# Rescheduling of the third rotary unit in the cross-attention stage: its add on VectorE and its high-half copy on ScalarE

A Trainium2 kernel in raw Bass, reviewed for correctness before it was run.

## The reference

~~~python
import numpy as np
import jax
import jax.numpy as jnp
def _softmax(x, axis=-1):
    return jax.nn.softmax(x, axis=axis)
def _gelu(x):
    return jax.nn.gelu(x, approximate=True)
def _silu(x):
    return jax.nn.silu(x)
def _sigmoid(x):
    return jax.nn.sigmoid(x)
def _layernorm(x, axis=-1, eps=1e-05):
    m = jnp.mean(x, axis=axis, keepdims=True)
    v = jnp.var(x, axis=axis, keepdims=True)
    return (x - m) / jnp.sqrt(v + eps)
def _scatter_add(tgt, idx, src, axis=0):
    return tgt.at[idx].add(src)
def _segment_sum(src, seg, n):
    return jax.ops.segment_sum(src, seg, n)
kernel_name = 'mk_decoder_preln_d1_seqx_r2_e99ebe'
def setup_inputs(seed: int=0):
    np.random.seed(seed)
    _w = jnp.asarray
    def _rec_inputs():
        import jax
        import jax.numpy as jnp
        _rk = jax.random.key(seed)
        x = 7.22e-05 + 1 * jax.random.normal(jax.random.fold_in(_rk, 1), (16, 256, 512), jnp.float32)
        _lenS = 256 - jax.random.randint(jax.random.fold_in(_rk, 7), (16,), 0, max(1, 256 // 4) + 1, jnp.int32)
        _lenS2 = 256 - jax.random.randint(jax.random.fold_in(_rk, 8), (16,), 0, max(1, 256 // 4) + 1, jnp.int32)
        _ctx_1024P = jax.random.normal(jax.random.fold_in(_rk, 11), (16, 16, 512), jnp.float32)
        _ctx_1024c = jax.random.dirichlet(jax.random.fold_in(_rk, 511), 0.3 * jnp.ones((16,), jnp.float32), (16, 256))
        _ctx_1024t = jnp.einsum('bsk,bkd->bsd', _ctx_1024c, _ctx_1024P)
        _ctx_1024t = _ctx_1024t * jax.lax.rsqrt(jnp.mean(jnp.square(_ctx_1024t)) + 1e-12) * 0.953939
        ctx_1024 = 4.13588e-05 + 0.999923 * (_ctx_1024t + 0.3 * jax.random.normal(jax.random.fold_in(_rk, 611), (16, 256, 512), jnp.float32))
        return (x, ctx_1024)
    x, ctx_1024 = _rec_inputs()
    def _L0_attn_setup():
        import jax, jax.numpy as jnp
        import numpy as np
        D_MODEL = 512
        N_HEADS = 16
        D_HEAD = D_MODEL // N_HEADS
        EPS_LN = 1e-05
        EPS_GATE = 1e-05
        EPS_DEN = 1e-05
        def _linear(x, w, b):
            return jnp.einsum('btd,od->bto', x, w) + b
        key = jax.random.key(seed)
        ks = jax.random.split(key, 4)
        B, T, D = (1, 1024, D_MODEL)
        x = jax.random.normal(ks[0], (B, T, D), dtype=jnp.float32)
        s = 1.0 / np.sqrt(D)
        qkv_w = jax.random.normal(ks[1], (3 * D, D), dtype=jnp.float32) * s
        gate_w = jax.random.normal(ks[2], (D, D), dtype=jnp.float32) * s
        proj_w = jax.random.normal(ks[3], (D, D), dtype=jnp.float32) * s
        return {'x': x, 'ln_g': jnp.ones((D,), jnp.float32), 'ln_b': jnp.zeros((D,), jnp.float32), 'qkv_w': qkv_w, 'qkv_b': jnp.zeros((3 * D,), jnp.float32), 'gate_w': gate_w, 'gate_b': jnp.zeros((D,), jnp.float32), 'proj_w': proj_w, 'proj_b': jnp.zeros((D,), jnp.float32)}
    _L0_attn_all = _L0_attn_setup()
    _L0_attn_in = {k: v for k, v in _L0_attn_all.items() if k in ('ln_g', 'ln_b', 'qkv_w', 'qkv_b', 'gate_w', 'gate_b', 'proj_w', 'proj_b')}
    del _L0_attn_all
    def _L0_xattn_setup():
        import jax, jax.numpy as jnp
        import numpy as np
        NUM_HEADS = 16
        ROPE_BASE = 10000.0
        def _apply_rope(x):
            b, h, l, d = x.shape
            half = d // 2
            inv_freq = 1.0 / ROPE_BASE ** (jnp.arange(0, half, dtype=jnp.float32) * 2.0 / d)
            t = jnp.arange(l, dtype=jnp.float32)
            freqs = t[:, None] * inv_freq[None, :]
            cos = jnp.repeat(jnp.cos(freqs), 2, axis=-1)
            sin = jnp.repeat(jnp.sin(freqs), 2, axis=-1)
            x1 = x[..., ::2]
            x2 = x[..., 1::2]
            rot = jnp.stack([-x2, x1], axis=-1).reshape(x.shape)
            return x * cos + rot * sin
        key = jax.random.key(seed)
        ks = jax.random.split(key, 8)
        B, L, D = (4, 1024, 512)
        inp = {'q': jax.random.normal(ks[0], (B, L, D), dtype=jnp.float32), 'k': jax.random.normal(ks[1], (B, L, D), dtype=jnp.float32), 'v': jax.random.normal(ks[2], (B, L, D), dtype=jnp.float32), 'Wq': jax.random.normal(ks[3], (D, D), dtype=jnp.float32) * 0.02, 'bq': jnp.zeros((D,), dtype=jnp.float32), 'Wk': jax.random.normal(ks[4], (D, D), dtype=jnp.float32) * 0.02, 'bk': jnp.zeros((D,), dtype=jnp.float32), 'Wv': jax.random.normal(ks[5], (D, D), dtype=jnp.float32) * 0.02, 'bv': jnp.zeros((D,), dtype=jnp.float32), 'Wo': jax.random.normal(ks[6], (D, D), dtype=jnp.float32) * 0.02, 'bo': jnp.zeros((D,), dtype=jnp.float32)}
        return inp
    _L0_xattn_all = _L0_xattn_setup()
    _L0_xattn_in = {k: v for k, v in _L0_xattn_all.items() if k in ('Wq', 'bq', 'Wk', 'bk', 'Wv', 'bv', 'Wo', 'bo')}
    del _L0_xattn_all
    def _L0_ffn_setup():
        import jax, jax.numpy as jnp
        import numpy as np
        QMAX = 127.0
        def _ste_round(v):
            return v + jax.lax.stop_gradient(jnp.round(v) - v)
        def _act_fake_quant(x, clip_factor):
            scale = jax.nn.sigmoid(clip_factor) * jnp.max(jnp.abs(x)) / QMAX
            return jnp.clip(_ste_round(x / scale), -QMAX - 1.0, QMAX) * scale
        def _weight_fake_quant(w):
            scale = jnp.max(jnp.abs(w), axis=1, keepdims=True) / QMAX
            return jnp.clip(_ste_round(w / scale), -QMAX - 1.0, QMAX) * scale
        key = jax.random.key(seed)
        k1, k2, k3, k4 = jax.random.split(key, 4)
        B, S, H, I = (8, 4096, 512, 1408)
        return {'x': jax.random.normal(k1, (B, S, H), dtype=jnp.float32), 'clip_x': jnp.full((1,), 4.0, dtype=jnp.float32), 'clip_down': jnp.full((1,), 4.0, dtype=jnp.float32), 'w_gate': jax.random.normal(k2, (I, H), dtype=jnp.float32) * 0.02, 'w_up': jax.random.normal(k3, (I, H), dtype=jnp.float32) * 0.02, 'w_down': jax.random.normal(k4, (H, I), dtype=jnp.float32) * 0.02}
    _L0_ffn_all = _L0_ffn_setup()
    _L0_ffn_in = {k: v for k, v in _L0_ffn_all.items() if k in ('clip_x', 'clip_down', 'w_gate', 'w_up', 'w_down')}
    del _L0_ffn_all
    return {'x': x, 'ctx_1024': ctx_1024, 'L0_attn_ln_g': _L0_attn_in['ln_g'], 'L0_attn_ln_b': _L0_attn_in['ln_b'], 'L0_attn_qkv_w': _L0_attn_in['qkv_w'], 'L0_attn_qkv_b': _L0_attn_in['qkv_b'], 'L0_attn_gate_w': _L0_attn_in['gate_w'], 'L0_attn_gate_b': _L0_attn_in['gate_b'], 'L0_attn_proj_w': _L0_attn_in['proj_w'], 'L0_attn_proj_b': _L0_attn_in['proj_b'], 'L0_xattn_Wq': _L0_xattn_in['Wq'], 'L0_xattn_bq': _L0_xattn_in['bq'], 'L0_xattn_Wk': _L0_xattn_in['Wk'], 'L0_xattn_bk': _L0_xattn_in['bk'], 'L0_xattn_Wv': _L0_xattn_in['Wv'], 'L0_xattn_bv': _L0_xattn_in['bv'], 'L0_xattn_Wo': _L0_xattn_in['Wo'], 'L0_xattn_bo': _L0_xattn_in['bo'], 'L0_ffn_clip_x': _L0_ffn_in['clip_x'], 'L0_ffn_clip_down': _L0_ffn_in['clip_down'], 'L0_ffn_w_gate': _L0_ffn_in['w_gate'], 'L0_ffn_w_up': _L0_ffn_in['w_up'], 'L0_ffn_w_down': _L0_ffn_in['w_down']}
def reference(x, ctx_1024, L0_attn_ln_g, L0_attn_ln_b, L0_attn_qkv_w, L0_attn_qkv_b, L0_attn_gate_w, L0_attn_gate_b, L0_attn_proj_w, L0_attn_proj_b, L0_xattn_Wq, L0_xattn_bq, L0_xattn_Wk, L0_xattn_bk, L0_xattn_Wv, L0_xattn_bv, L0_xattn_Wo, L0_xattn_bo, L0_ffn_clip_x, L0_ffn_clip_down, L0_ffn_w_gate, L0_ffn_w_up, L0_ffn_w_down):
    import jax
    import jax.numpy as jnp
    def _L0_attn_ref(x, ln_g, ln_b, qkv_w, qkv_b, gate_w, gate_b, proj_w, proj_b):
        import jax, jax.numpy as jnp
        import numpy as np
        D_MODEL = 512
        N_HEADS = 16
        D_HEAD = D_MODEL // N_HEADS
        EPS_LN = 1e-05
        EPS_GATE = 1e-05
        EPS_DEN = 1e-05
        def _linear(x, w, b):
            return jnp.einsum('btd,od->bto', x, w) + b
        B, T, D = x.shape
        H, Dh = (N_HEADS, D_HEAD)
        mu = jnp.mean(x, axis=-1, keepdims=True)
        var = jnp.mean((x - mu) ** 2, axis=-1, keepdims=True)
        x_norm = (x - mu) / jnp.sqrt(var + EPS_LN) * ln_g + ln_b
        qkv = _linear(x_norm, qkv_w, qkv_b)
        q, k, v = jnp.split(qkv, 3, axis=-1)
        gate_sig = jax.nn.sigmoid(_linear(x, gate_w, gate_b))
        gate_norm = gate_sig / (jnp.mean(gate_sig, axis=-1, keepdims=True) + EPS_GATE)
        q = q * gate_norm
        k = k * gate_norm
        def heads(t):
            return t.reshape(B, T, H, Dh).transpose(0, 2, 1, 3)
        q, k, v = (heads(q).astype(jnp.float32), heads(k).astype(jnp.float32), heads(v).astype(jnp.float32))
        q = jax.nn.elu(q) + 1.0
        k = jax.nn.elu(k) + 1.0
        kv = jnp.einsum('bhtd,bhtm->bhtdm', k, v)
        kv_cum = jnp.cumsum(kv, axis=2)
        out_num = jnp.einsum('bhtd,bhtdm->bhtm', q, kv_cum)
        k_cum = jnp.cumsum(k, axis=2)
        out_den = jnp.einsum('bhtd,bhtd->bht', q, k_cum)[..., None] + EPS_DEN
        out = out_num / out_den
        out = out.astype(x_norm.dtype).transpose(0, 2, 1, 3).reshape(B, T, D)
        return _linear(out, proj_w, proj_b)
    def _L0_xattn_ref(q, k, v, Wq, bq, Wk, bk, Wv, bv, Wo, bo):
        import jax, jax.numpy as jnp
        import numpy as np
        NUM_HEADS = 16
        ROPE_BASE = 10000.0
        def _apply_rope(x):
            b, h, l, d = x.shape
            half = d // 2
            inv_freq = 1.0 / ROPE_BASE ** (jnp.arange(0, half, dtype=jnp.float32) * 2.0 / d)
            t = jnp.arange(l, dtype=jnp.float32)
            freqs = t[:, None] * inv_freq[None, :]
            cos = jnp.repeat(jnp.cos(freqs), 2, axis=-1)
            sin = jnp.repeat(jnp.sin(freqs), 2, axis=-1)
            x1 = x[..., ::2]
            x2 = x[..., 1::2]
            rot = jnp.stack([-x2, x1], axis=-1).reshape(x.shape)
            return x * cos + rot * sin
        B, L, D = q.shape
        H = NUM_HEADS
        hd = D // H
        def proj(x, W, b):
            y = x @ W.T + b
            return y.reshape(B, L, H, hd).transpose(0, 2, 1, 3)
        qh = _apply_rope(proj(q, Wq, bq))
        kh = _apply_rope(proj(k, Wk, bk))
        vh = proj(v, Wv, bv)
        scores = jnp.einsum('bhld,bhtd->bhlt', qh, kh) / jnp.sqrt(jnp.float32(hd))
        causal_mask = jnp.tril(jnp.ones((L, L), dtype=bool))
        scores = jnp.where(causal_mask, scores, -jnp.inf)
        probs = jax.nn.softmax(scores, axis=-1)
        attn = jnp.einsum('bhlt,bhtd->bhld', probs, vh)
        attn = attn.transpose(0, 2, 1, 3).reshape(B, L, D)
        return attn @ Wo.T + bo
    def _L0_ffn_ref(x, clip_x, clip_down, w_gate, w_up, w_down):
        import jax, jax.numpy as jnp
        import numpy as np
        QMAX = 127.0
        def _ste_round(v):
            return v + jax.lax.stop_gradient(jnp.round(v) - v)
        def _act_fake_quant(x, clip_factor):
            scale = jax.nn.sigmoid(clip_factor) * jnp.max(jnp.abs(x)) / QMAX
            return jnp.clip(_ste_round(x / scale), -QMAX - 1.0, QMAX) * scale
        def _weight_fake_quant(w):
            scale = jnp.max(jnp.abs(w), axis=1, keepdims=True) / QMAX
            return jnp.clip(_ste_round(w / scale), -QMAX - 1.0, QMAX) * scale
        xq = _act_fake_quant(x, clip_x[0])
        gate = jnp.einsum('bsh,ih->bsi', xq, _weight_fake_quant(w_gate))
        up = jnp.einsum('bsh,ih->bsi', xq, _weight_fake_quant(w_up))
        h = _act_fake_quant(jax.nn.silu(gate) * up, clip_down[0])
        return jnp.einsum('bsi,hi->bsh', h, _weight_fake_quant(w_down))
    x = x + _L0_attn_ref(_layernorm(x, axis=-1), L0_attn_ln_g, L0_attn_ln_b, L0_attn_qkv_w, L0_attn_qkv_b, L0_attn_gate_w, L0_attn_gate_b, L0_attn_proj_w, L0_attn_proj_b)
    x = x + _L0_xattn_ref(_layernorm(x, axis=-1), ctx_1024, ctx_1024, L0_xattn_Wq, L0_xattn_bq, L0_xattn_Wk, L0_xattn_bk, L0_xattn_Wv, L0_xattn_bv, L0_xattn_Wo, L0_xattn_bo)
    x = x + _L0_ffn_ref(_layernorm(x, axis=-1), L0_ffn_clip_x, L0_ffn_clip_down, L0_ffn_w_gate, L0_ffn_w_up, L0_ffn_w_down)
    return x
_drawn_inputs = setup_inputs
def setup_inputs(seed=0):
    import zlib
    import numpy as np
    out = dict(_drawn_inputs(seed))
    spreads = {'L0_attn_ln_g': (1.0, 0.2),
     'L0_attn_ln_b': (0.0, 0.1),
     'L0_attn_qkv_b': (0.0, 0.1),
     'L0_attn_gate_b': (0.0, 0.8),
     'L0_attn_proj_b': (0.0, 0.1),
     'L0_xattn_bq': (0.0, 0.8),
     'L0_xattn_bk': (0.0, 0.8),
     'L0_xattn_bv': (0.0, 0.1),
     'L0_xattn_bo': (0.0, 0.1)}
    factors = {'L0_attn_gate_w': 4.49, 'L0_xattn_Wq': 5.824, 'L0_xattn_Wk': 5.716}
    for name, (base, spread) in spreads.items():
        noise = np.random.default_rng([zlib.crc32(name.encode()), seed]).standard_normal(out[name].shape)
        drawn = base * np.exp(spread * noise) if base else spread * noise
        out[name] = jnp.asarray(drawn.astype(out[name].dtype))
    for name, factor in factors.items():
        out[name] = (out[name] * factor).astype(out[name].dtype)
    return out
~~~

## The kernel before

This version passed the check below.

Parts that the change does not touch are left out, as marked.

~~~python
from contextlib import ExitStack
import concourse.bass as bass
from concourse import mybir
F32, F16, BF16 = mybir.dt.float32, mybir.dt.float16, mybir.dt.bfloat16
ALU, ACT, AX = mybir.AluOpType, mybir.ActivationFunctionType, mybir.AxisListType
B, T, D, P = 16, 256, 512, 128
H = 16
HD = D // H
NT = T // P
NK = D // P
NQ = D // P
FF = 1408
NF = FF // P
EPS = 1e-5
WS = 256.0
QMAX = 127.0
ROUND = 12582912.0
FB = 512
NB = B * T // FB
BT = FB // P
NS = NB // 2
HIGH, LOW = 0, 1
GATE, Q1, K1, V1, PROJ = range(5)
Q2, K2, V2, OUT2 = range(5, 9)
BIAS_OF = {GATE: 0, Q1: 1, K1: 2, V1: 3, PROJ: 4, Q2: 5, K2: 6, OUT2: 7}
class Signal:
    def __init__(self, ctx, nc, name, per):
        self.sem, self.per = ctx.enter_context(nc.semaphore(name)), per
# ... lines 29 to 32 left out
def build_prep(nc, io, keep):
# ... lines 34 to 36 left out
    with ExitStack() as ctx:
        sb = lambda n, s, d: ctx.enter_context(nc.sbuf_tensor(n, s, d))
        sem = lambda n: ctx.enter_context(nc.semaphore(n))
# ... lines 40 to 47 left out
        ps = [ctx.enter_context(nc.psum_tensor(f"prep_ps{n}", [P, D], F32)) for n in range(2)]
# ... lines 49 to 123 left out
def build_linear(nc, io, keep):
    W, bias = keep["W"], keep["bias"]
    with ExitStack() as ctx:
        sb = lambda n, s, d: ctx.enter_context(nc.sbuf_tensor("a_" + n, s, d))
        pb = lambda n: ctx.enter_context(nc.psum_tensor("a_" + n, [P, D], F32))
# ... lines 129 to 272 left out
        def _(act):
# ... lines 274 to 292 left out
            def exps(b, u):
# ... lines 294 to 298 left out
                a.activation(relu[:, u % 2, :], gated[:, u % 2, :], ACT.Relu, scale=rgate[:, u % NT:u % NT + 1]).then_inc(relu_ok.sem, 1)
            def highs(b, u):
                kind, t = u // NT, u % NT
                act.wait_ge(*feat_ok.at(b, u + 1))
# ... lines 303 to 327 left out
            def round_(front, ahead, back):
# ... lines 329 to 337 left out
                for q in range(NQ):
# ... lines 339 to 350 left out
                    if front is not None and q < 2:
                        highs(front, q)
                if front is not None:
                    highs(front, 2)
                    highs(front, 3)
            rounds(act, round_)
        @block.vector
# ... lines 358 to 573 left out
def build_cross(nc, io, keep):
    W, bias = keep["W"], keep["bias"]
    scale = 1.0 / float(HD) ** 0.5
    with ExitStack() as ctx:
        sb = lambda n, s, d: ctx.enter_context(nc.sbuf_tensor("c_" + n, s, d))
        pb = lambda n: ctx.enter_context(nc.psum_tensor("c_" + n, [P, D], F32))
# ... lines 580 to 613 left out
        Q, K = 0, 1
        NM0, NM1 = H // 4, H // 2
        NM = NM0 + NM1
# ... lines 617 to 646 left out
                if ahead is not None:
                    if past(ahead):
                        sp.wait_ge(*xn_ok.at(ahead, 0))
                        sp.wait_ge(*stats.at(ahead, 0))
                    sp.dma_start(x[:, :, :], io["x1"][bass.ds(ahead * T, T), :].rearrange("(t p) d -> p t d", p=P)).then_inc(x_in.sem, 16)
                if back is not None and past(back):
                    sp.wait_ge(*xrb_ok.at(back, 0))
                if ahead is not None and past(ahead):
                    sp.wait_ge(*ch_ok.at(ahead, 0))
                    sp.wait_ge(*cl_ok.at(ahead, 0))
                if back is not None:
                    sp.dma_start(xr[:, :, :], io["x1"][bass.ds(back * T, T), :].rearrange("(t p) d -> p t d", p=P)).then_inc(xr_in.sem, 16)
                if ahead is not None:
                    sp.dma_start(con[:, :, :], io["ctxT"][:, bass.ds(ahead * T, T)].rearrange("(k p) t -> p k t", p=P)).then_inc(con_in.sem, 16)
                if back is not None:
                    sp.wait_ge(*x2_ok.at(back, NT))
                    sp.dma_start(io["x2"][bass.ds(back * T, T), :].rearrange("(t p) d -> p t d", p=P), xrb[:, :, :]).then_inc(x2_out.sem, 16)
            rounds(sp, round_)
            sp.wait_ge(*x2_out.at(B, 0))
        @block.gpsimd
        def _(pool):
            g = nc.gpsimd
            def norm_factors(b):
                s = [small[:, n, :] for n in range(4)]
                if past(b):
                    pool.wait_ge(*xn_ok.at(b, 0))
                pool.wait_ge(*moments.at(b, NT))
                g.tensor_tensor(s[0], mv[:, :, 1], keep["eps"][:, :], ALU.add).then_inc(norm.sem, 1)
                pool.wait_ge(*norm.at(b, 1))
                g.tensor_tensor(s[1], s[0], keep["mhalf"][:, 0:NT], ALU.pow).then_inc(norm.sem, 1)
                pool.wait_ge(*norm.at(b, 2))
                g.tensor_tensor(s[2], mv[:, :, 0], s[1], ALU.mult).then_inc(norm.sem, 1)
                pool.wait_ge(*norm.at(b, 3))
                g.tensor_tensor(s[3], s[2], keep["minus"][:, :], ALU.mult).then_inc(norm.sem, 1)
            def norm_low(b, t):
                if past(b):
                    pool.wait_ge(*xt_full.at(b, 0))
                pool.wait_ge(*xnh_ok.at(b, t + 1))
                g.tensor_tensor(xnl[:, t, :], xn[:, t, :], xnh[:, t, :], ALU.subtract).then_inc(xnl_ok.sem, 1)
            def biased_x(b, t):
                if t == 0:
                    pool.wait_ge(*xr_in.at(b, 16))
                    if past(b):
                        pool.wait_ge(*x2_out.at(b, 0))
                        pool.wait_ge(*away_ok.at(b, 0))
                g.tensor_tensor(xrb[:, t, :], xr[:, t, :], bias[:, BIAS_OF[OUT2], :], ALU.add).then_inc(xrb_ok.sem, 1)
            def rotate(b, u):
                t = u % NT
                r, w = raw[:, u % 2, :].rearrange("p (h c) -> p h c", c=HD), turn[:, u % 2, :].rearrange("p (h c) -> p h c", c=HD)
                cos = keep["rope"][:, t, 0, :].unsqueeze(1).broadcast_to([P, H, HD])
                sin = keep["rope"][:, t, 1, :].unsqueeze(1).broadcast_to([P, H, HD])
                pool.wait_ge(*raw_ok.at(b, u + 1))
                if u >= 2 or past(b):
                    pool.wait_ge(*feat_ok.at(b, u - 1))
                for c in range(2):
                    g.tensor_tensor(w[:, :, c::2], r[:, :, 1 - c::2], sin[:, :, c::2], ALU.mult).then_inc(sin_ok.sem, 1)
                pool.wait_ge(*sin_ok.at(b, 2 * u + 2))
                g.tensor_tensor(r, r, cos, ALU.mult).then_inc(cos_ok.sem, 1)
            def lows(b, u):
                kind, t = u // NT, u % NT
                slot = 2 if kind == K else 1
                pool.wait_ge(*high_ok.at(b, u + 1))
                g.tensor_tensor(parts[:, kind, t, :, slot * HD:(slot + 1) * HD], feat[:, u % 2, :].rearrange("p (h c) -> p h c", c=HD),
                                parts[:, kind, t, :, 0:HD], ALU.subtract).then_inc(low_ok.sem, 1)
            def round_(front, ahead, back):
                if front is not None:
                    pool.wait_ge(*ch_ok.at(front, 1))
                    g.tensor_tensor(conT[:, LOW, :, :], con[:, :, :], conT[:, HIGH, :, :], ALU.subtract).then_inc(cl_ok.sem, 1)
                if front is not None:
                    rotate(front, 0)
                    rotate(front, 1)
                if back is not None:
                    biased_x(back, 0)
                if ahead is not None:
                    norm_factors(ahead)
                if front is not None:
                    lows(front, 0)
                    rotate(front, 2)
                if back is not None:
                    biased_x(back, 1)
                if front is not None:
                    lows(front, 1)
                if front is not None:
                    rotate(front, 3)
                    lows(front, 2)
                for q in range(NQ):
                    if front is not None and q == 1:
                        lows(front, 3)
                    if back is not None:
                        if past(back):
                            pool.wait_ge(*out_full.at(back, 0))
                        pool.wait_ge(*oh_ok.at(back, q + 1))
                        g.tensor_tensor(oT[:, LOW, q, :], o[:, q % 2, :], oT[:, HIGH, q, :], ALU.subtract).then_inc(ol_ok.sem, 1)
                    if ahead is not None and q in (0, 1):
                        norm_low(ahead, q)
                if back is not None:
                    s = [smallb[:, n, :] for n in range(4)]
                    fac = keep["factors"]
                    pool.wait_ge(*moments_b.at(back, NT))
                    g.tensor_tensor(s[0], mvb[:, :, 1], keep["eps"][:, :], ALU.add).then_inc(norm_b.sem, 1)
                    g.tensor_tensor(s[2], mvb[:, :, 0], keep["minus"][:, :], ALU.mult).then_inc(norm_b.sem, 1)
                    pool.wait_ge(*norm_b.at(back, 2))
                    g.tensor_tensor(s[1], s[0], keep["mhalf"][:, 0:NT], ALU.pow).then_inc(norm_b.sem, 1)
                    pool.wait_ge(*norm_b.at(back, 3))
                    pool.wait_ge(*far_ok.at(back, NT))
                    g.tensor_tensor(s[3], far_x[:, :], s[1], ALU.mult).then_inc(norm_b.sem, 1)
                    g.tensor_tensor(fac[:, bass.ds(back, 1), 0:NT], s[1].unsqueeze(1), keep["plus"][:, :].unsqueeze(1), ALU.mult).then_inc(norm_b.sem, 1)
                    g.tensor_tensor(fac[:, bass.ds(back, 1), NT:2 * NT], s[2].unsqueeze(1), s[1].unsqueeze(1), ALU.mult).then_inc(norm_b.sem, 1)
                    g.tensor_tensor(fac[:, bass.ds(back, 1), 2 * NT:3 * NT], far_x[:, :].unsqueeze(1), s[1].unsqueeze(1), ALU.mult).then_inc(norm_b.sem, 1)
            rounds(pool, round_)
        @block.scalar
        def _(act):
            a = nc.scalar
            def turned_x(b, t):
                act.wait_ge(*xt_full.at(b, t + 1))
                a.activation(xT[:, t, :, :], pj[t][:, :].bitcast(F16).rearrange("p (k c) -> p k c", c=P), ACT.Copy).then_inc(xT_ok.sem, 1)
            def k_evict(b, n):
                half, t = n // NT, n % NT
                act.wait_ge(*k_turned.at(b, n + 1))
                if past(b) and n == 0:
                    act.wait_ge(*sc_full.at(b, 0))
                a.activation(stack[0:3 * HD, K, half * 8:half * 8 + 8, t * P:(t + 1) * P],
                             tr[1][0:3 * HD, :].bitcast(F16).rearrange("p (h c) -> p h c", c=P), ACT.Copy).then_inc(k_stack.sem, 1)
            def highs(b, u):
                kind, t = u // NT, u % NT
                act.wait_ge(*feat_ok.at(b, u + 1))
                if past(b):
                    act.wait_ge(*q_turned.at(b, 0))
                    act.wait_ge(*k_turned.at(b, 0))
                out = parts[:, kind, t, :, :].rearrange("p h (s c) -> p h s c", c=HD)
                out = out[:, :, 0:3:2, :] if kind == Q else out[:, :, 0:2, :]
                src = feat[:, u % 2, :].rearrange("p (h s c) -> p h s c", s=1, c=HD).broadcast_to([P, H, 2, HD])
                a.activation(out, src, ACT.Copy).then_inc(high_ok.sem, 1)
            def values(b, t):
                act.wait_ge(*pj_full.at(b, 2 * NT + t + 1))
                if past(b):
                    act.wait_ge(*ov_full.at(b, 0))
                a.activation(v[:, t, :], pj[t][:, :], ACT.Copy, scale=1.0 / WS).then_inc(v_ok.sem, 1)
            def norms(b, t):
                act.wait_ge(*norm.at(b, 4))
                if past(b):
                    act.wait_ge(*xnl_ok.at(b, t + 1 - NT))
                    act.wait_ge(*xt_full.at(b, 0))
                a.activation(xn[:, t, :], x[:, t, :], ACT.Identity, bias=small[:, 3, t:t + 1], scale=small[:, 1, t:t + 1]).then_inc(xn_ok.sem, 1)
                act.wait_ge(*xn_ok.at(b, t + 1))
                a.activation(xnh[:, t, :], xn[:, t, :], ACT.Copy).then_inc(xnh_ok.sem, 1)
            def context(b):
                act.wait_ge(*con_in.at(b, 16))
                if past(b):
                    act.wait_ge(*pj_full.at(b, 0))
                a.activation(conT[:, HIGH, :, :], con[:, :, :], ACT.Copy).then_inc(ch_ok.sem, 1)
            def output_high(b, q):
                act.wait_ge(*o_ok.at(b, q + 1))
                if past(b):
                    act.wait_ge(*out_full.at(b, 0))
                a.activation(oT[:, HIGH, q, :], o[:, q % 2, :], ACT.Copy).then_inc(oh_ok.sem, 1)
            def exps(b, h):
                act.wait_ge(*sc_full.at(b, h + 1))
                if past(b) and h == 0:
                    act.wait_ge(*ov_full.at(b, 0))
                a.activation(probs[:, h, :], sc[h % 2][:, 0:3 * P], ACT.Exp, scale=scale).then_inc(probs_ok.sem, 1)
            def round_(front, ahead, back):
                if front is not None:
                    context(front)
                    turned_x(front, 0)
                    turned_x(front, 1)
                for n in range(4):
                    if back is not None:
                        k_evict(back, n)
                if front is not None:
                    highs(front, 0)
                    highs(front, 1)
                if ahead is not None:
                    norms(ahead, 0)
                    norms(ahead, 1)
                if front is not None:
                    highs(front, 2)
                for h in range(H):
                    if back is not None:
                        exps(back, h)
                    if front is not None and h == 12:
                        highs(front, 3)
                    if back is not None and h in (10, 14):
                        output_high(back, (h - 10) // 4)
                if back is not None:
                    output_high(back, 2)
                    output_high(back, 3)
                if front is not None:
                    values(front, 0)
                    values(front, 1)
            rounds(act, round_)
        @block.vector
        def _(dve):
            d = nc.vector
            def moments_of(b):
                dve.wait_ge(*x_in.at(b, 16))
                for t in range(NT):
                    d.bn_stats(st6[:, t, :], x[:, t, :]).then_inc(stats.sem, 1)
                if past(b):
                    dve.wait_ge(*norm.at(b, 0))
                dve.wait_ge(*stats.at(b, NT))
                d.memset(carrier[:, :], 0.0)
                for t in range(NT):
                    d.bn_aggr(mv[:, t, :], st6[:, t, :]).then_inc(moments.sem, 1)
            def biased(b, u):
                dve.wait_ge(*pj_full.at(b, u + 1))
                if u >= 2 or past(b):
                    dve.wait_ge(*feat_ok.at(b, u - 1))
                d.scalar_tensor_tensor(out=raw[:, u % 2, :], in0=pj[u % NT][:, :], scalar=1.0 / WS, in1=bias[:, BIAS_OF[Q2 + u // NT], :],
                                       op0=ALU.mult, op1=ALU.add).then_inc(raw_ok.sem, 1)
            def rotated(b, u):
                dve.wait_ge(*cos_ok.at(b, u + 1))
                if u >= 2 or past(b):
                    dve.wait_ge(*high_ok.at(b, u - 1))
                    dve.wait_ge(*low_ok.at(b, u - 1))
                d.tensor_tensor(feat[:, u % 2, :], raw[:, u % 2, :], turn[:, u % 2, :], ALU.add).then_inc(feat_ok.sem, 1)
            def q_evict(b, n):
                half, t = n // NT, n % NT
                dve.wait_ge(*q_turned.at(b, n + 1))
                if past(b) and n == 0:
                    dve.wait_ge(*sc_full.at(b, 0))
                d.tensor_copy(stack[0:3 * HD, Q, half * 8:half * 8 + 8, t * P:(t + 1) * P],
                              tr[0][0:3 * HD, :].bitcast(F16).rearrange("p (h c) -> p h c", c=P)).then_inc(q_stack.sem, 1)
            def largest(b, m):
                dve.wait_ge(*max_full.at(b, m + 1))
                if past(b) and m == 0:
                    dve.wait_ge(*low_full.at(b, 0))
                if m < NM0:
                    out, src = least[:, 0, 4 * m:4 * m + 4], sc[m % 2][:, :].rearrange("p (h c) -> p h c", c=P)
                else:
                    n = m - NM0
                    out, src = least[:, 1, 2 * n:2 * n + 2], sc[m % 2][:, :].rearrange("p (h c) -> p h c", c=T)
                d.tensor_reduce(out=out, in_=src, axis=AX.X, op=ALU.max, negate=True).then_inc(max_ok.sem, 1)
            def least_evict(b):
                dve.wait_ge(*low_full.at(b, 1))
                src = tr[0][3 * HD:P, 0:T // 2].bitcast(F16).unsqueeze(1).broadcast_to([HD, H // 2, T])
                for half in range(2):
                    d.tensor_copy(stack[3 * HD:P, Q, half * 8:half * 8 + 8, :], src).then_inc(low_stack.sem, 1)
            def normalized(b, q):
                dve.wait_ge(*ov_full.at(b, q + 1))
                if q >= 2 or past(b):
                    dve.wait_ge(*o_ok.at(b, q - 1))
                d.reciprocal(rden[:, q % 2, :], ov[q % 2][:, T:2 * T]).then_inc(rden_ok.sem, 1)
                dve.wait_ge(*rden_ok.at(b, q + 1))
                if q >= 2 or past(b):
                    dve.wait_ge(*oh_ok.at(b, q - 1))
                    dve.wait_ge(*ol_ok.at(b, q - 1))
                d.tensor_tensor(o[:, q % 2, :], ov[q % 2][:, 0:T], rden[:, q % 2, :], ALU.mult).then_inc(o_ok.sem, 1)
            def outermost(b, t):
                dve.wait_ge(*x2_ok.at(b, t + 1))
                d.bn_stats(st6b[:, t, :], xrb[:, t, :]).then_inc(stats_b.sem, 1)
                dve.wait_ge(*stats_b.at(b, t + 1))
                d.memset(carrier[:, :], 0.0)
                d.bn_aggr(mvb[:, t, :], st6b[:, t, :]).then_inc(moments_b.sem, 1)
                dve.wait_ge(*moments_b.at(b, t + 1))
                if t > 0 or past(b):
                    dve.wait_ge(*far_ok.at(b, t))
                d.tensor_scalar(xm[:, :], xrb[:, t, :], mvb[:, t, 0:1], None, ALU.subtract).then_inc(away_ok.sem, 1)
                dve.wait_ge(*away_ok.at(b, t + 1))
                d.tensor_reduce(out=far_x[:, t:t + 1], in_=xm[:, :], axis=AX.X, op=ALU.max,
                                apply_absolute_value=True).then_inc(far_ok.sem, 1)
            def round_(front, ahead, back):
                for n in range(4):
                    if back is not None:
                        q_evict(back, n)
                    if n == 0 and back is not None and past(back):
                        outermost(back - 1, 1)
                    if front is not None and n % 2 == 1:
                        biased(front, n // 2)
                    if n == 2 and ahead is not None:
                        moments_of(ahead)
                for m in range(NM):
                    if back is not None:
                        largest(back, m)
                    if front is not None:
                        if m == 1:
                            rotated(front, 0)
                        if m == 3:
                            rotated(front, 1)
                        if m == 5:
                            biased(front, 2)
                        if m == 8:
                            rotated(front, 2)
                if back is not None:
                    least_evict(back)
                if front is not None:
                    biased(front, 3)
                if back is not None:
                    normalized(back, 0)
                if front is not None:
                    rotated(front, 3)
                if back is not None:
                    for q in range(1, NQ):
                        normalized(back, q)
                    if past(back):
                        dve.wait_ge(*norm_b.at(back, 0))
                    for t in range(NT):
                        dve.wait_ge(*out_full.at(back, t + 1))
                        dve.wait_ge(*xrb_ok.at(back, t + 1))
                        d.scalar_tensor_tensor(out=xrb[:, t, :], in0=tr[t][:, :], scalar=1.0 / WS, in1=xrb[:, t, :],
                                               op0=ALU.mult, op1=ALU.add).then_inc(x2_ok.sem, 1)
                        if t == 0:
                            outermost(back, 0)
            d.memset(least[:, :, :], 0.0).then_inc(zeros.sem, 1)
            rounds(dve, round_)
            outermost(B - 1, 1)
        @block.tensor
        def _(pe):
            mm = nc.tensor.matmul
            def turn_x(b, t):
                if past(b):
                    pe.wait_ge(*v_ok.at(b, t + 1 - NT))
                pe.wait_ge(*xnl_ok.at(b, t + 1))
                out = pj[t][:, :].bitcast(F16)
                for part, src in ((HIGH, xnh), (LOW, xnl)):
                    for k in range(NK):
                        c = (part * NK + k) * P
                        last = nc.tensor.transpose(out[:, c:c + P], src[:, t, k * P:(k + 1) * P], keep["eye16"][:, :])
                last.then_inc(xt_full.sem, 1)
            def project(b, u, k):
                w, t = Q2 + u // NT, u % NT
                if k == 0:
                    if u == NT:
                        pe.wait_ge(*cl_ok.at(b, 1))
                    if u < NT:
                        pe.wait_ge(*xT_ok.at(b, t + 1))
                    else:
                        pe.wait_ge(*raw_ok.at(b, u - NT + 1))
                h, l = (xT[:, t, part * NK + k, :] if w == Q2 else conT[:, part, k, t * P:(t + 1) * P] for part in (HIGH, LOW))
                mm(pj[t][:, :], h, W[:, w, HIGH, k, :], start=(k == 0), stop=False)
                mm(pj[t][:, :], h, W[:, w, LOW, k, :], start=False, stop=False)
                last = mm(pj[t][:, :], l, W[:, w, HIGH, k, :], start=False, stop=(k == NK - 1))
                if k == NK - 1:
                    last.then_inc(pj_full.sem, 1)
            def turn_parts(b, n):
                turns_q, half, t = n % 2 == 0, n // 4, n // 2 % 2
                bank, full, stacked = (tr[0], q_turned, q_stack) if turns_q else (tr[1], k_turned, k_stack)
                if n == 0:
                    pe.wait_ge(*low_ok.at(b, 4))
                if n >= 2:
                    pe.wait_ge(*stacked.at(b, n // 2))
                elif past(b):
                    pe.wait_ge(*x2_ok.at(b, n + 1 - NT))
                out = bank[:, :].bitcast(F16)
                for j in range(8):
                    last = nc.tensor.transpose(out[0:3 * HD, j * P:(j + 1) * P], parts[:, Q if turns_q else K, t, half * 8 + j, :], keep["eye16"][:, :])
                last.then_inc(full.sem, 1)
            def maxima(b, m):
                q, k = stack[0:3 * HD, Q, :, :], stack[0:3 * HD, K, :, :]
                if m == 0:
                    pe.wait_ge(*q_stack.at(b, 4))
                    pe.wait_ge(*k_stack.at(b, 4))
                if m >= 2:
                    pe.wait_ge(*max_ok.at(b, m - 1))
                elif past(b):
                    pe.wait_ge(*probs_ok.at(b, m - 1))
                out = sc[m % 2]
                if m < NM0:
                    mm(out[:, :], keep["eyeb"][:, :], keep["far"][:, 0, :], start=True, stop=False, skip_group_check=True)
                    for j in range(4):
                        h = 4 * m + j
                        last = mm(out[:, j * P:(j + 1) * P], q[:, h, 0:P], k[:, h, 0:P], start=False, stop=True, skip_group_check=True)
                else:
                    mm(out[:, :].rearrange("p (h c) -> p h c", c=T)[:, :, P:T], keep["eyeb"][:, :],
                       keep["far"][:, 0, 0:2 * P].rearrange("p (h c) -> p h c", c=P), start=True, stop=False, skip_group_check=True)
                    for j in range(2):
                        h = 2 * (m - NM0) + j
                        last = mm(out[:, j * T:(j + 1) * T], q[:, h, P:T], k[:, h, :], start=False, stop=True, skip_group_check=True)
                last.then_inc(max_full.sem, 1)
            def turn_least(b):
                pe.wait_ge(*max_ok.at(b, NM))
                pe.wait_ge(*q_stack.at(b, 4))
                for t in range(NT):
                    last = nc.tensor.transpose(tr[0][3 * HD:P, :].bitcast(F16)[:, t * P:(t + 1) * P], least[:, t, :], keep["eye16"][:, :],
                                               tile_position=(0, 3 * HD))
                last.then_inc(low_full.sem, 1)
            def scores(b, h):
                if h % 8 == 0:
                    pe.wait_ge(*low_stack.at(b, h // 8 + 1))
                if h == 0 and not past(b):
                    pe.wait_ge(*picks_in.at(0, 16))
                if h >= 2:
                    pe.wait_ge(*probs_ok.at(b, h - 1))
                else:
                    pe.wait_ge(*max_ok.at(b, NM - 1 + h))
                q, k, out = stack[:, Q, h, :], stack[:, K, h, :], sc[h % 2]
                mm(out[:, :].rearrange("p (n c) -> p n c", c=P)[:, 0:3:2, :], keep["eyeb"][:, :],
                   keep["far"][:, 1, 0:2 * P].rearrange("p (n c) -> p n c", c=P), start=True, stop=False, skip_group_check=True)
                mm(out[:, 0:T], k[:, 0:P], q, start=False, stop=True, skip_group_check=True)
                mm(out[:, T:3 * P], k[:, P:T], q[:, P:T], start=False, stop=True, skip_group_check=True).then_inc(sc_full.sem, 1)
            def weigh(b, q, c):
                if c == 0:
                    pe.wait_ge(*probs_ok.at(b, 4 * q + 4))
                    if q == 0:
                        pe.wait_ge(*v_ok.at(b, NT))
                    if q >= 2 or past(b):
                        pe.wait_ge(*o_ok.at(b, q - 1))
                for t in range(NT):
                    for j in range(4):
                        h = 4 * q + j
                        lhs = v[:, t, h * HD:(h + 1) * HD] if c == 0 else keep["ones"][:, :]
                        rhs = probs[:, h, 0:T] if t == 0 else probs[:, h, T:3 * P]
                        last = mm(ov[q % 2][j * HD:(j + 1) * HD, c + t * P:c + T], lhs, rhs, start=(t == 0), stop=(t == 1),
                                  tile_position=(0, j * HD))
                if c == T:
                    last.then_inc(ov_full.sem, 1)
            def project_out(b, t):
                if t == 0:
                    pe.wait_ge(*ol_ok.at(b, NQ))
                    pe.wait_ge(*low_stack.at(b, 2))
                else:
                    pe.wait_ge(*k_stack.at(b, 4))
                for k in range(NK):
                    h, l = (oT[:, part, k, t * P:(t + 1) * P] for part in (HIGH, LOW))
                    mm(tr[t][:, :], h, W[:, OUT2, HIGH, k, :], start=(k == 0), stop=False)
                    mm(tr[t][:, :], h, W[:, OUT2, LOW, k, :], start=False, stop=False)
                    last = mm(tr[t][:, :], l, W[:, OUT2, HIGH, k, :], start=False, stop=(k == NK - 1))
                last.then_inc(out_full.sem, 1)
            pe.wait_ge(zeros.sem, 1)
            def round_(front, ahead, back):
                if front is not None:
                    turn_x(front, 0)
                    turn_x(front, 1)
                for n in range(8):
                    if back is not None:
                        turn_parts(back, n)
                    if front is not None:
                        project(front, n // 4, n % 4)
                for m in range(NM):
                    if front is not None and m % 3 != 2:
                        n = m // 3 * 2 + m % 3
                        project(front, 2 + n // 4, n % 4)
                    if back is not None:
                        maxima(back, m)
                if back is not None:
                    turn_least(back)
                if front is not None:
                    project(front, 4, 0)
                    project(front, 4, 1)
                for h in range(H):
                    if back is not None:
                        scores(back, h)
                        if h % 4 in (1, 2) and h > 4:
                            weigh(back, h // 4 - 1, 0 if h % 4 == 1 else T)
                if back is not None:
                    weigh(back, 3, 0)
                    weigh(back, 3, T)
                if front is not None:
                    for n in range(2, 8):
                        project(front, 4 + n // 4, n % 4)
                if back is not None:
                    project_out(back, 0)
                    project_out(back, 1)
            rounds(pe, round_)
def block_rounds(round_):
    round_(None, 0, 1)
    for b in range(NB):
        round_(b, b + 1 if b + 1 < NB else None, b % 2)
def build_ffn_weights(nc, io, keep):
    gate_t, up_t, down_t = keep["gate_t"], keep["up_t"], keep["down_t"]
    tiles = [(io["w_gate"], gate_t, n, D) for n in range(NF)] + [(io["w_up"], up_t, n, D) for n in range(NF)]
    tiles += [(io["w_down"], down_t, n, FF) for n in range(NK)]
    N, NL = len(tiles), 8
    with ExitStack() as ctx:
        sb = lambda n, s, d: ctx.enter_context(nc.sbuf_tensor("w_" + n, s, d))
        sem = lambda n: ctx.enter_context(nc.semaphore("w_" + n))
# ... lines 1113 to 1125 left out
        turned = [ctx.enter_context(nc.psum_tensor(f"w_turned{n}", [P, 2048], BF16)) for n in range(2)]
        spread = ctx.enter_context(nc.psum_tensor("w_spread", [P, D], F32))
# ... lines 1128 to 1230 left out
def build_ffn_up(nc, io, keep):
    with ExitStack() as ctx:
        sb = lambda n, s, d: ctx.enter_context(nc.sbuf_tensor("u_" + n, s, d))
        pb = lambda n: ctx.enter_context(nc.psum_tensor("u_" + n, [P, FB], F32))
# ... lines 1235 to 1244 left out
        GROUPS = [(0, 4), (4, 8), (8, NF)]
# ... lines 1246 to 1363 left out
def build_ffn_down(nc, io, keep):
    with ExitStack() as ctx:
        sb = lambda n, s, d: ctx.enter_context(nc.sbuf_tensor("d_" + n, s, d))
        sig = lambda n, per: Signal(ctx, nc, "d_" + n, per)
        sem = lambda n: ctx.enter_context(nc.semaphore("d_" + n))
        GROUPS = [(0, 4), (4, 8), (8, NF)]
        NG = len(GROUPS)
# ... lines 1371 to 1376 left out
        ps = [ctx.enter_context(nc.psum_tensor(f"d_ps{n}", [P, D], F32)) for n in range(4)]
# ... lines 1378 to 1472 left out
def build_ffn(nc, io, keep):
    with ExitStack() as ctx:
        sb = lambda n, s, d: ctx.enter_context(nc.sbuf_tensor(n, s, d))
# ... lines 1476 to 1485 left out
STAGES = (build_linear, build_cross, build_ffn)
def build(nc, io, stages=STAGES):
    with ExitStack() as ctx:
        sb = lambda n, s, d: ctx.enter_context(nc.sbuf_tensor(n, s, d))
        keep = {"factors": sb("factors", [P, B, 3 * NT], F32), "eyeb": sb("eyeb", [P, P], BF16)}
        with ExitStack() as inner:
            sb = lambda n, s, d: inner.enter_context(nc.sbuf_tensor(n, s, d))
# ... lines 1493 to 1545 left out
def program(nc, arrays, stages=STAGES, debug=False):
    import numpy as np
    io = {n: nc.dram_tensor("in_" + n, a.shape, mybir.dt.from_np(np.dtype(a.dtype)), kind="ExternalInput").ap() for n, a in arrays.items()}
    io["w"] = [io[f"w{n}"] for n in range(9)]
    for n in ("x1", "x2"):
        io[n] = nc.dram_tensor(n, (B * T, D), F32, kind="ExternalOutput" if debug else "Internal").ap()
    io["h"] = nc.dram_tensor("hidden", (NS, P, NF, FB), F32, kind="Internal").ap()
    io["out"] = nc.dram_tensor("out", (B * T, D), F32, kind="ExternalOutput").ap()
# ... lines 1554 to 1563 left out
~~~

## The change

In each round of `build_cross`, the front batch's projection and rotary work is interleaved with the back batch's attention. The change lets the first exponentials of the back batch start sooner on ScalarE by moving the high-half copy of unit 2 from before the head loop to after head 2. On VectorE it places unit 2's rotary add after `least_evict`, next to `biased(front, 3)`, so that it sits close to its later consumer. The arithmetic and the buffers are meant to stay as they were.

~~~diff
--- before.py
+++ after.py
@@ -818,15 +818,13 @@
                     highs(front, 1)
                 if ahead is not None:
                     norms(ahead, 0)
                     norms(ahead, 1)
-                if front is not None:
-                    highs(front, 2)
                 for h in range(H):
                     if back is not None:
                         exps(back, h)
-                    if front is not None and h == 12:
-                        highs(front, 3)
+                    if front is not None and h in (2, 12):
+                        highs(front, 2 + h // 12)
                     if back is not None and h in (10, 14):
                         output_high(back, (h - 10) // 4)
                 if back is not None:
                     output_high(back, 2)
@@ -929,8 +927,9 @@
                             rotated(front, 2)
                 if back is not None:
                     least_evict(back)
                 if front is not None:
+                    rotated(front, 2)
                     biased(front, 3)
                 if back is not None:
                     normalized(back, 0)
                 if front is not None:
~~~

## The check

The check is the build for the chip, then a run in the instruction-level simulator with its race detector on. The run must end, and the outputs must be finite and agree with the reference within bounds. The ways it can end:

A. it passes
B. a data race: two accesses to the same memory (SBUF, PSUM or DRAM) that nothing orders, a PSUM bank conflict among them
C. a semaphore race: a wait that different increments can meet, or an increment or clear that is not ordered with a wait and can change what the wait sees
D. deadlock or hang: instructions wait on each other for ever, whether the build finds the cycle, the simulator stops, or the run times out
E. NaN or inf turns up in an output or on the way
F. wrong values: finite, but they differ from the reference by more than the check allows
G. a read of memory that was never written or still holds another tile's data, or an access out of bounds
H. the build refuses the kernel: no space, an operand or instruction that the hardware rules do not allow, or a check of the builder such as low-precision accumulation
I. the chip stops the program with an error

## The review, before the run

**Units and calls per round.** There are four front units. Unit u uses slot u % 2 of `raw`, `turn` and `feat`. The `at(b, n)` body is not shown; its uses read as `per * b + n`, with per = 4 for `feat_ok`.

The old VectorE code calls `rotated(front, 2)` under `if m == 8:`. NM = 4 + 8 = 12, so that branch runs. The change adds `rotated(front, 2)` after `least_evict`, and the hunk keeps the m == 8 call as an unchanged context line. VectorE therefore issues rotated 0, 1, 2, 2, 3, which is five increments of `feat_ok` where every wait assumes four.

**feat, slot 0 (first danger).** Take front = 0. The first `rotated(0, 2)` raises `feat_ok` to 3. ScalarE's `highs(0, 2)` waits `feat_ok.at(0, 3)`, is released, and reads `feat[:, 0, :]`.

The second `rotated(0, 2)` writes `feat[:, 0, :]` again. Its waits are `cos_ok` >= 3, `high_ok.at(b, u - 1)` = 1 and `low_ok` >= 1, all met before the first call. It does not wait for `high_ok` >= 3 or `low_ok` >= 3. Nothing orders this write against the ScalarE read.

GpSimd's `lows(0, 2)` reads the same slot after `high_ok` >= 3 and has no order against the second write unless ScalarE supplies one. The rewritten values are equal, but the accesses still conflict by address. With back = None in this round, the two adds stand next to each other on VectorE and ScalarE has no exponentials in the way.

**feat, slot 1.** The second call raises `feat_ok` to 4. `highs(0, 3)` waits `feat_ok.at(0, 4)`, so it passes before `rotated(0, 3)` has written slot 1. That write waits for `cos_ok` >= 4, `high_ok` >= 2 and `low_ok` >= 2. The read and the write are unordered, and the read can take unit 1's query features as key features.

**Later rounds.** After round 0 the count is 5. `highs(1, 0)` waits for 4 + 1 = 5, already met, so it may run before `rotated(1, 0)`. The surplus grows by one each round. Without a race report, the key and query parts would be wrong and the output would differ.

**Semaphore race.** All `feat_ok` increments come from VectorE in program order, so value 4 always belongs to the second call. The wait is met by the wrong instruction, but not by an ambiguous one.

**Deadlock.** Surplus increments only loosen `wait_ge`. The ScalarE move holds up: `exps(back, 0..2)` need `sc_full`, hence `least_evict`, which follows the m == 8 add on VectorE. `highs(front, 2)` at h == 2 thus finds `feat_ok` raised. `rotated(front, 3)` needs `cos_ok` at 4 and `high_ok` and `low_ok` at 2, and `highs(front, 0)` and `highs(front, 1)` still come before the head loop. No cycle was found.

**Other places checked.**
- `2 + h // 12` gives 2 at h = 2 and 3 at h = 12, so each high copy runs once and `high_ok` still counts four per round.
- `parts` is read by `turn_parts` in the following round after `low_ok.at(b, 4)`; moving a copy within the round keeps that order.
- `raw` and `turn` slot 0 are only read by the extra add. The next `biased` into that slot comes after `rotated(front, 3)` on VectorE, whose wait for `cos_ok` at 4 rests on the `raw_ok` of `biased(front, 3)`, issued after the extra add; GpSimd's next `rotate` there waits for the `raw_ok` of that next `biased`.
- PSUM: `sc`, `pj`, `tr` and `ov` keep their writers, readers and waits. The extra add uses SBUF only.
- Shapes, dtypes and space are unchanged, so the build has nothing new to refuse. Slot 1 was written by unit 1, so a stale read is finite and initialised.

The Trainium skill's page "Trainium Architecture — The Big Picture" says that engines run their own streams and synchronise only through semaphores. Queue position on VectorE therefore gives ScalarE no protection.

**Least trusted place:** the added `rotated(front, 2)` beside the surviving m == 8 call, with its effect on `feat` and `feat_ok`. The race detector should stop the first front round before values are compared.

Chances: A 2%, B 87%, C 3%, D 2%, E 1%, F 4%, G 0.5%, H 0.3%, I 0.2%.

Forecast: B.

## The result

The version failed with a data race.

~~~text
RaceCondition: Single-core race (core 0)
WRITE(c_feat) without proper synchronization with prior op WRITE(c_feat) which is DVE instruction #956, but this WRITE is only synchronized with DVE instructions through #955.
Prior Instruction I-4195 : DVE TensorTensor wait:S[c_low_ok]>=1 out=[dt.float32@c_feat_set:[[1024, 128], [1, 512]]] in=[dt.float32@c_raw_set:[[1024, 128], [1, 512]], dt.float32@c_turn_set:[[1024, 128], [1, 512]]] op=AluOpType.add  update:S[c_feat_ok]++1
Current Instruction I-4199 : DVE TensorTensor wait:S[c_low_ok]>=1 out=[dt.float32@c_feat_set:[[1024, 128], [1, 512]]] in=[dt.float32@c_raw_set:[[1024, 128], [1, 512]], dt.float32@c_turn_set:[[1024, 128], [1, 512]]] op=AluOpType.add  update:S[c_feat_ok]++1
~~~

## The repair

A later version passed the same check. Against the failing version:

~~~diff
--- before.py
+++ after.py
@@ -917,20 +917,18 @@
                     if back is not None:
                         largest(back, m)
                     if front is not None:
                         if m == 1:
                             rotated(front, 0)
                         if m == 3:
                             rotated(front, 1)
                         if m == 5:
                             biased(front, 2)
-                        if m == 8:
-                            rotated(front, 2)
                 if back is not None:
                     least_evict(back)
                 if front is not None:
                     rotated(front, 2)
                     biased(front, 3)
                 if back is not None:
                     normalized(back, 0)
                 if front is not None:
                     rotated(front, 3)
~~~

## Why

**The fault.** The change adds `rotated(front, 2)` after `least_evict(back)`, but the call under `if m == 8:` stays. NM = H // 4 + H // 2 = 12, so that branch runs in every round with a front. VectorE then issues unit 2's add twice: into the same slot, `feat[:, 0, :]`, with the same waits.

**How the message comes about.**
- `rotated(b, u)` waits `low_ok.at(b, u - 1)` and `high_ok.at(b, u - 1)` when `u >= 2`. Both printed instructions are a TensorTensor add from `c_raw` and `c_turn` to `c_feat` with `wait:S[c_low_ok]>=1`.
- A value of 1 fits b = 0, u = 2. Unit 3 of batch 0 would ask for 2, and units 0 and 1 of batch 0 do not wait on `low_ok` if `past(0)` is false, as its name suggests. So I-4195 and I-4199 are the two calls of `rotated(0, 2)`.
- In a sound schedule, `rotated(0, 2)` is ordered after the previous writer of its slot, `rotated(0, 0)`. It waits for `high_ok` >= 1, and `highs(0, 0)` itself waited for `feat_ok` >= 1.
- For the second call, the previous writer of the slot is the first call. A wait that needs the third `feat_ok` increment, such as `high_ok` >= 3, would order the two. The second call asks again for `cos_ok` >= 3, `high_ok` >= 1 and `low_ok` >= 1, and all of these were met before the first call wrote.

Hence the current write is "only synchronized with DVE instructions through #955", while the first call is #956. #955 would fit `biased(0, 2)`: `cos_ok` >= 3 comes from `rotate(0, 2)`, which waited for that op's `raw_ok`. The numbering scheme is not printed, so this last match is a reading.

**Further damage, not run.** Each round with a front gains a fifth `feat_ok` increment against waits written for four. `highs(0, 3)` waits for 4, which the second call reaches before `rotated(0, 3)` writes slot 1. If `per` is 4 for `feat_ok`, the surplus grows by one each round.

**The repair.** Deleting `if m == 8:` and `rotated(front, 2)` under it is the whole repair. The add is then issued once, after `least_evict(back)`, and `rotated` runs for units 0, 1, 2 and 3, one `feat_ok` increment each. The second write is gone and the count agrees again with the `feat_ok` waits in `highs`, `rotate` and `biased`, so this cures the fault. A wait for the first call's `feat_ok` increment, placed between the two calls, would have ordered the writes but left the fifth increment (not run).

**What has nothing to do with it.** The ScalarE lines `if front is not None and h in (2, 12):` and `highs(front, 2 + h // 12)` are unchanged by the repair and are in the version that passed. The later place of the add passed with them. The call at m == 8 was also sound alone, as in the version before the change, with the older ScalarE order. Keeping it and deleting the new line instead is not run with the new ScalarE order.

**Not settled.** The run stopped at the first report. It does not show whether the ScalarE or GpSimd accesses to `feat` would have been reported next, or what values the outputs would have had. The bodies of `rounds`, `past` and `at` are left out.

## On a chip

The reported pair alone would probably do no harm, since both adds read the same unchanged `raw` and `turn` slots and write equal values; no run or page shows this case. The surplus `feat_ok` increment could do harm: ScalarE could copy slot 1 before `rotated(0, 3)` writes it and take unit 1's features as unit 3's, which could give wrong attention without an error. This rests on the code's counts and was not run on a chip.

## The review in hindsight

The review was right in cause and letter. The deciding step was reading the hunk's context: "the hunk keeps the m == 8 call as an unchanged context line", which led to the count "rotated 0, 1, 2, 2, 3". It also evaluated the waits of the second call and found them "all met before the first call", which is exactly why the detector saw no ordering.

One gap is a pair it left out. The review named the second write against ScalarE's read in `highs(0, 2)`, and GpSimd's read in `lows(0, 2)`. The detector reported the write against the earlier write of the same engine. The review did not list that pair; its closing remark covers only what queue position gives ScalarE.

The code showed that pair before any run. `rotated` itself waits for `high_ok` of the slot's last user, and elsewhere VectorE waits for its own increments, as in `dve.wait_ge(*rden_ok.at(b, q + 1))`. In these places the kernel does not rely on VectorE's program order alone.

## What to carry to other kernels

When a change moves a call to another place in a schedule, check that the old call is gone, and count how often each unit is issued per round. A repeated call reuses waits that are already met, so those waits do not order its write after the first one; here the race detector reported this although both writes were on one engine and, by the code, had equal values. Count the semaphore increments too: an extra issue adds one that can release later waits early.
